# A change to a kernel

A Trainium2 kernel in Tile for eight cores. Each change is traced through the code before it is run; then its result is given, and at the end why.

## The inputs

From the reference program:

~~~python
kernel_name = 'mk_audio_tower_d2_tok_audfeat256_r4_e47ce2'
~~~

The reference program's inputs, by name, type and shape, before any split over the cores:

~~~text
x: bfloat16 [32, 512, 128]
L0_tok_kernel: bfloat16 [3, 128, 64]
L0_tok_bias: bfloat16 [64]
L0_tok_beta: bfloat16 [64]
L0_tok_moving_mean: bfloat16 [64]
L0_tok_moving_var: bfloat16 [64]
L0_attn_Q: bfloat16 [8, 32, 64]
L0_attn_K: bfloat16 [8, 32, 64]
L0_attn_VO: bfloat16 [8, 64, 64]
L0_ffn_W1: bfloat16 [64, 256]
L0_ffn_b1: bfloat16 [256]
L0_ffn_Wg: bfloat16 [256, 8]
L0_ffn_bg: bfloat16 [8]
L0_ffn_Wd: bfloat16 [8, 256, 64]
L0_ffn_bd: bfloat16 [8, 64]
L1_attn_Wq: bfloat16 [64, 64]
L1_attn_Wk: bfloat16 [64, 64]
L1_attn_Wv: bfloat16 [64, 64]
L1_attn_Wo: bfloat16 [64, 64]
L1_ffn_router_w1: bfloat16 [64, 32]
L1_ffn_router_b1: bfloat16 [32]
L1_ffn_router_w2: bfloat16 [32, 6]
L1_ffn_router_b2: bfloat16 [6]
L1_ffn_expert_w1: bfloat16 [6, 64, 64]
L1_ffn_expert_b1: bfloat16 [6, 64]
L1_ffn_expert_w2: bfloat16 [6, 64, 64]
L1_ffn_expert_b2: bfloat16 [6, 64]
L1_ffn_expert_w3: bfloat16 [6, 64, 64]
L1_ffn_expert_b3: bfloat16 [6, 64]
~~~

## The kernel

This version passes the check below.

~~~python
import contextlib
import concourse.bass as bass
import concourse.tile as tile
from concourse import mybir
F32 = mybir.dt.float32
F16 = mybir.dt.float16
BF = mybir.dt.bfloat16
OP = mybir.AluOpType
AF = mybir.ActivationFunctionType
AX = mybir.AxisListType
NB = 4
def input_shard_spec():
    return {"x": (("core_a", "core_b", "hbm"), None, None)}
def colblk(j):
    return (j % 2) * 2 + j // 2
class K:
    def __init__(self, tc, ins, outs, pools):
        self.tc, self.nc, self.out = tc, tc.nc, outs[0]
        self.ins = {n: v[tuple(slice(None) for _ in v.shape)] for n, v in ins.items()}
        self.cp, self.wp, self.pp, self.mA, self.mB, self.sp, self.vp = pools
        self.act = 0.0
        self.dve = 0.0
    def pick(self, n, half=False, bias=False):
        ca = n / 1.2 + (144 if bias else 51)
        cd = n / (1.92 if half else 0.96) + (130 if bias else 68)
        if self.act + ca < self.dve + cd:
            self.act += ca
            return True
        self.dve += cd
        return False
    def evict(self, out, in_, n, half=False):
        if self.pick(n, half):
            self.nc.scalar.copy(out=out, in_=in_)
        else:
            self.nc.vector.tensor_copy(out=out, in_=in_)
    def evict_relu(self, out, in_, n, bias):
        if self.pick(n, bias=True):
            self.nc.scalar.activation(out=out, in_=in_, func=AF.Relu, bias=bias)
        else:
            self.nc.vector.tensor_scalar(out=out, in0=in_, scalar1=bias, scalar2=0.0, op0=OP.add, op1=OP.max)
    def setup_a(self):
        nc, ins, cp, mA = self.nc, self.ins, self.cp, self.mA
        V, G, S, T = nc.vector, nc.gpsimd, nc.scalar, nc.tensor
        sy, ac = nc.sync, nc.scalar
        self.x_in = [cp.tile([128, 4, 128], BF, name=f"xin{b}") for b in range(NB)]
        kraw = cp.tile([128, 3, 64], BF, name="kraw")
        qk = cp.tile([128, 4, 64], BF, name="qkraw")
        bnr = cp.tile([128, 4, 64], BF, name="bnr")
        x = ins["x"]
        sy.dma_start(out=self.x_in[0][:], in_=x[0].rearrange("(p j) c -> p j c", j=4))
        ac.dma_start(out=kraw[:], in_=ins["L0_tok_kernel"].rearrange("k c o -> c k o"))
        for i, n in enumerate(("L0_attn_Q", "L0_attn_K")):
            (sy if i else ac).dma_start(out=qk[:, 2 * i:2 * i + 2, :], in_=ins[n].rearrange("(g h) r d -> (h r) g d", g=2))
        for i, n in enumerate(("L0_tok_bias", "L0_tok_moving_mean", "L0_tok_moving_var", "L0_tok_beta")):
            (sy if i % 2 else ac).dma_start(out=bnr[:, i, :], in_=ins[n].unsqueeze(0).to_broadcast([128, 64]))
        vo = cp.tile([128, 4, 64], BF, name="voraw")
        w1 = cp.tile([64, 256], BF, name="w1raw")
        wg = cp.tile([128, 2, 8], BF, name="wg")
        wd = cp.tile([128, 2, 8, 64], BF, name="wd")
        l1 = cp.tile([64, 4, 64], BF, name="l1raw")
        rw1 = cp.tile([64, 32], BF, name="rw1raw")
        ew1 = cp.tile([64, 6, 64], BF, name="ew1raw")
        rows = cp.tile([32, 128], BF, name="rows")
        bgr = cp.tile([128, 8], BF, name="bgr")
        bdp = cp.tile([128, 4, 64], BF, name="bdp")
        b3p = cp.tile([128, 4, 64], BF, name="b3p")
        G.memset(bdp[:], 0.0)
        G.memset(b3p[:], 0.0)
        w2 = cp.tile([128, 3, 128], BF, name="w2bd")
        w3 = cp.tile([128, 3, 128], BF, name="w3bd")
        rw2 = cp.tile([128, 8], BF, name="rw2p")
        idf = cp.tile([128, 128], F32, name="idf")
        G.memset(idf[:], 1.0)
        G.affine_select(out=idf[:], in_=idf[:], pattern=[[-1, 128]], compare_op=OP.is_equal, fill=0.0,
                        base=0, channel_multiplier=1)
        G.memset(w2[:], 0.0)
        G.memset(w3[:], 0.0)
        G.memset(rw2[:], 0.0)
        G.memset(rw2[32:33, :], -60000.0)
        G.memset(rows[:], 0.0)
        sy.dma_start(out=self.x_in[1][:], in_=x[1].rearrange("(p j) c -> p j c", j=4))
        sy.dma_start(out=vo[:], in_=ins["L0_attn_VO"].rearrange("(g h) d e -> (h d) g e", g=4))
        sy.dma_start(out=w1[:], in_=ins["L0_ffn_W1"])
        sy.dma_start(out=rows[0:2, :], in_=ins["L0_ffn_b1"].rearrange("(m p) -> m p", p=128))
        sy.dma_start(out=rows[2:5, :], in_=ins["L1_ffn_expert_b1"].rearrange("(g a) h -> g (a h)", a=2))
        sy.dma_start(out=rows[5:8, :], in_=ins["L1_ffn_expert_b2"].rearrange("(g a) h -> g (a h)", a=2))
        sy.dma_start(out=rows[8:9, 0:32], in_=ins["L1_ffn_router_b1"].unsqueeze(0))
        sy.dma_start(out=wg[:], in_=ins["L0_ffn_Wg"].rearrange("(m p) e -> p m e", p=128))
        sy.dma_start(out=bgr[:], in_=ins["L0_ffn_bg"].unsqueeze(0).to_broadcast([128, 8]))
        for j in range(4):
            sy.dma_start(out=bdp[32 * j:32 * j + 8, j, :], in_=ins["L0_ffn_bd"])
            sy.dma_start(out=b3p[32 * j:32 * j + 6, j, :], in_=ins["L1_ffn_expert_b3"])
        for m in range(2):
            sy.dma_start(out=wd[:, m], in_=ins["L0_ffn_Wd"][:, m * 128:(m + 1) * 128, :].rearrange("e p c -> p e c"))
        for i, n in enumerate(("Wq", "Wk", "Wv", "Wo")):
            sy.dma_start(out=l1[:, i, :], in_=ins["L1_attn_" + n])
        for b in range(2, NB):
            sy.dma_start(out=self.x_in[b][:], in_=x[b].rearrange("(p j) c -> p j c", j=4))
        sy.dma_start(out=rw1[:], in_=ins["L1_ffn_router_w1"])
        sy.dma_start(out=rw2[0:32, 0:6], in_=ins["L1_ffn_router_w2"])
        sy.dma_start(out=rw2[32:33, 0:6], in_=ins["L1_ffn_router_b2"].unsqueeze(0))
        sy.dma_start(out=ew1[:], in_=ins["L1_ffn_expert_w1"].rearrange("e d h -> d e h"))
        for a in range(2):
            sy.dma_start(out=w2[a * 64:(a + 1) * 64, :, a * 64:(a + 1) * 64],
                         in_=ins["L1_ffn_expert_w2"].rearrange("(g a) h f -> a h g f", a=2)[a])
            sy.dma_start(out=w3[a * 64:(a + 1) * 64, :, a * 64:(a + 1) * 64],
                         in_=ins["L1_ffn_expert_w3"].rearrange("(g a) h f -> a h g f", a=2)[a])
        idb = cp.tile([128, 128], BF, name="idb")
        idh = cp.tile([128, 128], F16, name="idh")
        V.tensor_copy(out=idb[:], in_=idf[:])
        V.tensor_copy(out=idh[:], in_=idf[:])
        cA = cp.tile([64, 128], BF, name="cA")
        cB = cp.tile([64, 128], BF, name="cB")
        V.memset(cA[:], 0.0)
        V.memset(cB[:], 0.0)
        V.tensor_scalar(out=cA[:, 0:64], in0=idf[0:64, 0:64], scalar1=-1.0 / 64, scalar2=None, op0=OP.add)
        V.tensor_copy(out=cB[:, 64:128], in_=cA[:, 0:64])
        self.mhalf = cp.tile([128, 4], F32, name="mhalf")
        G.memset(self.mhalf[:], -0.5)
        self.qpad = []
        for i in range(2):
            t_ = cp.tile([128, 8, 512], F16, name=f"qpad{i}")
            for g in range(2):
                (G if g else V).memset(t_[:, 4 * g:4 * g + 4, :], 0.0)
            self.qpad.append(t_)
        self.xh = []
        for i in range(2):
            t_ = cp.tile([128, 4, 66], F16, name=f"xh{i}")
            G.memset(t_[:, :, 64:66], 1.0)
            self.xh.append(t_)
        self.idf, self.idb, self.idh, self.cA, self.cB = idf, idb, idh, cA, cB
        kq = cp.tile([128, 3, 64], BF, name="kq")
        V.tensor_scalar(out=kq[:], in0=kraw[:], scalar1=0.0, scalar2=0.5, op0=OP.is_ge, op1=OP.subtract)
        self.kq = kq
        bnA = cp.tile([128, 64], F32, name="bnA")
        bnB = cp.tile([128, 64], F32, name="bnB")
        inv = cp.tile([128, 64], F32, name="bninv")
        V.tensor_scalar(out=inv[:], in0=bnr[:, 2, :], scalar1=1e-3, scalar2=None, op0=OP.add)
        S.activation(out=inv[:], in_=inv[:], func=AF.Sqrt)
        V.reciprocal(out=inv[:], in_=inv[:])
        V.tensor_scalar(out=bnA[:], in0=inv[:], scalar1=4.0, scalar2=None, op0=OP.mult)
        G.tensor_tensor(out=bnB[:], in0=bnr[:, 0, :], in1=bnr[:, 1, :], op=OP.subtract)
        G.tensor_tensor(out=bnB[:], in0=bnB[:], in1=inv[:], op=OP.mult)
        G.tensor_tensor(out=bnB[:], in0=bnB[:], in1=bnr[:, 3, :], op=OP.add)
        self.bnA, self.bnB = bnA, bnB
        self.off = dict(q=0, k=256, w1=512, rw1=768, ew1=896, g=1280, v=1408)
        wall = cp.tile([64, 1280], BF, name="wall")
        pt = mA.tile([64, 4, 128], BF, name="mA")
        for i in range(4):
            T.transpose(pt[:, i, :], qk[:, i, :], idb[:])
        V.tensor_copy(out=wall[:, 0:512], in_=pt[:].rearrange("p i c -> p (i c)"))
        self.wall = wall
        self.wA = cp.tile([128, 1472], F16, name="wA")
        self.wB = cp.tile([128, 1472], F16, name="wB")
        self.raw = (vo, w1, l1, rw1, ew1, rows)
        self.wg, self.wd, self.bgr, self.bdp, self.b3p = wg, wd, bgr, bdp, b3p
        self.w2, self.w3, self.rw2 = w2, w3, rw2
        for pool, wt, cm in ((self.mA, self.wA, cA), (self.mB, self.wB, cB)):
            pc = pool.tile([128, 512], F32, name="mA" if pool is self.mA else "mB")
            T.matmul(pc[:], lhsT=cm[:], rhs=wall[:, 0:512], start=True, stop=True)
            if pool is self.mA:
                V.tensor_copy(out=wt[:, 0:512], in_=pc[:])
            else:
                S.copy(out=wt[:, 0:512], in_=pc[:])
    def center(self, lo, hi, src):
        for wt, cm in ((self.wA, self.cA), (self.wB, self.cB)):
            pc = self.mB.tile([128, 512], F32, name="mB")
            self.nc.tensor.matmul(pc[:, 0:hi - lo], lhsT=cm[:], rhs=src, start=True, stop=True)
            self.evict(wt[:, lo:hi], pc[:, 0:hi - lo], hi - lo)
            yield
    def setup_b(self):
        nc, cp, mB = self.nc, self.cp, self.mB
        V, G, S, T = nc.vector, nc.gpsimd, nc.scalar, nc.tensor
        vo, w1, l1, rw1, ew1, rows = self.raw
        cA, cB, idf, idb, wall = self.cA, self.cB, self.idf, self.idb, self.wall
        self.Gp = [cp.tile([128, 4, 32], F16, name=f"Gp{i}") for i in range(2)]
        self.Gq = [cp.tile([128, 4, 32], F16, name=f"Gq{i}") for i in range(2)]
        for t_ in self.Gp + self.Gq:
            G.memset(t_[:], 0.0)
        cD = cp.tile([64, 128], BF, name="cD")
        cBD = cp.tile([128, 128], BF, name="cBD")
        G.memset(cBD[:], 0.0)
        G.tensor_copy(out=cD[:, 0:64], in_=cA[:, 0:64])
        G.tensor_copy(out=cD[:, 64:128], in_=cA[:, 0:64])
        G.tensor_copy(out=cBD[0:64, 0:64], in_=cA[:, 0:64])
        G.tensor_scalar(out=cBD[64:128, 64:128], in0=idf[64:128, 64:128], scalar1=-1.0 / 64, scalar2=None, op0=OP.add)
        yield
        vo16 = cp.tile([128, 4, 64], F16, name="vo16")
        pc = mB.tile([128, 512], F32, name="mB")
        T.matmul(pc[:, 0:256], lhsT=cBD[:], rhs=vo[:].rearrange("p g e -> p (g e)"), start=True, stop=True)
        self.evict(vo16[:].rearrange("p g e -> p (g e)"), pc[:, 0:256], 256)
        self.vo16 = vo16
        yield
        pb = mB.tile([128, 32], BF, name="mB")
        T.transpose(pb[:], rows[:], idb[0:32, 0:32])
        bcol = cp.tile([128, 9], F32, name="bcol")
        V.tensor_copy(out=bcol[:], in_=pb[:, 0:9])
        V.memset(bcol[32:33, 8:9], 1.0)
        self.bcol = bcol
        G.memset(wall[:, 768:896], 0.0)
        G.tensor_copy(out=wall[:, 512:768], in_=w1[:])
        G.tensor_copy(out=wall[:, 768:800], in_=rw1[:])
        G.tensor_copy(out=wall[:, 896:1280], in_=ew1[:].rearrange("p e h -> p (e h)"))
        yield
        yield from self.center(512, 768, wall[:, 512:768])
        r4i = cp.tile([128, 4], mybir.dt.int32, name="r4i")
        r4 = cp.tile([128, 4], F32, name="r4")
        G.iota(r4i[:], pattern=[[1, 4]], base=0, channel_multiplier=4)
        G.tensor_copy(out=r4[:], in_=r4i[:])
        G.tensor_scalar(out=r4[:], in0=r4[:], scalar1=1.0, scalar2=None, op0=OP.max)
        V.reciprocal(out=r4[:], in_=r4[:])
        rcp = mB.tile([128, 2, 256], F32, name="mB")
        rcr = cp.tile([128, 4, 128], F32, name="rcr")
        G.tensor_copy(out=rcr[:], in_=r4[:].unsqueeze(2).to_broadcast([128, 4, 128]))
        yield
        for j in range(4):
            T.matmul(rcp[:, j % 2, j // 2::2], lhsT=rcr[:, j, :], rhs=idf[:], start=True, stop=True)
        rc = cp.tile([128, 2, 256], F32, name="rc")
        self.evict(rc[:], rcp[:], 512)
        yield
        self.mask = []
        for hu in range(2):
            m0 = cp.tile([128, 2, 256], F32, name=f"mask{hu}0")
            G.affine_select(out=m0[:], in_=rc[:], pattern=[[1, 2], [2, 256]], compare_op=OP.is_ge, fill=0.0,
                            base=-hu, channel_multiplier=-2)
            m1 = cp.tile([128, 2, 128], F32, name=f"mask{hu}1")
            G.affine_select(out=m1[:], in_=rc[:, :, 128:256], pattern=[[1, 2], [2, 128]], compare_op=OP.is_ge, fill=0.0,
                            base=-hu, channel_multiplier=-2)
            self.mask.append((m0, m1))
            yield
        yield from self.center(768, 1280, wall[:, 768:1280])
        gt = cp.tile([64, 64], F16, name="gt")
        pg = mB.tile([64, 64], F32, name="mB")
        T.matmul(pg[:], lhsT=l1[:, 1, :], rhs=l1[:, 0, :], start=True, stop=True)
        self.evict(gt[:], pg[:], 64)
        yield
        wot = cp.tile([64, 64], BF, name="wot")
        pw = mB.tile([64, 64], BF, name="mB")
        T.transpose(pw[:], l1[:, 3, :], idb[0:64, 0:64])
        self.evict(wot[:], pw[:], 64)
        yield
        wh = cp.tile([64, 192], F16, name="wh")
        pg2 = mB.tile([64, 192], F32, name="mB")
        T.matmul(pg2[:, 0:128], lhsT=gt[:], rhs=cD[:], start=True, stop=True)
        T.matmul(pg2[:, 128:192], lhsT=l1[:, 2, :], rhs=wot[:], start=True, stop=True)
        self.evict(wh[:], pg2[:], 192)
        yield
        yield from self.center(1280, 1472, wh[:])
        vbd = cp.tile([128, 2, 64], F16, name="vbd")
        G.tensor_copy(out=vbd[:, 0, :], in_=self.wA[:, 1408:1472])
        G.tensor_copy(out=vbd[:, 1, :], in_=self.wB[:, 1408:1472])
        self.vbd = vbd
        self.A1 = []
        for i in range(2):
            row = []
            for hu in range(2):
                t_ = cp.tile([128, 2, 256], F16, name=f"A1_{i}{hu}")
                G.memset(t_[:, :, 0:128], 0.0)
                row.append(t_)
            self.A1.append(row)
        yield
    def ln(self, h, pool, tag, xh=None):
        nc, wp = self.nc, self.wp
        V, G, T = nc.vector, nc.gpsimd, nc.tensor
        st = wp.tile([128, 4, 6], F32, name="lnst" + tag)
        mv = wp.tile([128, 4, 2], F32, name="lnmv" + tag)
        for s in range(4):
            V.bn_stats(out=st[:, s, :], in_=h[:, s, :])
        for s in range(4):
            V.bn_aggr(out=mv[:, s, :], in_=st[:, s, :])
        self.dve += 840
        yield
        r = wp.tile([128, 4], F32, name="lnr" + tag)
        G.tensor_scalar(out=r[:], in0=mv[:, :, 1], scalar1=1e-5, scalar2=None, op0=OP.add)
        G.tensor_tensor(out=r[:], in0=r[:], in1=self.mhalf[:], op=OP.pow)
        xs = wp.tile([128, 4, 64], F16, name="xh2" + tag)
        G.tensor_tensor(out=xs[:], in0=h[:], in1=r[:].unsqueeze(2).to_broadcast([128, 4, 64]), op=OP.mult)
        if xh is not None:
            G.tensor_copy(out=xh[:, :, 0:64], in_=xs[:])
        yield
        px = self.pt([128, 2, 128], F16) if pool is None else pool.tile([128, 2, 128], F16, name="mA")
        for i in range(2):
            T.transpose(px[:, i, :], xs[:, 2 * i:2 * i + 2, :].rearrange("p a c -> p (a c)"), self.idh[:])
        return px
    def proj(self, out, w_lo, n, xT):
        T = self.nc.tensor
        T.matmul(out[:, 0:256], lhsT=self.wA[:, w_lo:w_lo + n], rhs=xT, start=True, stop=True)
        T.matmul(out[:, 256:512], lhsT=self.wB[:, w_lo:w_lo + n], rhs=xT, start=True, stop=True)
    def pre(self, b, st):
        nc, wp, mA = self.nc, self.wp, self.mA
        V, G, S, T = nc.vector, nc.gpsimd, nc.scalar, nc.tensor
        aT = wp.tile([128, 516], BF, name="aT")
        G.memset(aT[:, 512:516], 0.5)
        px = mA.tile([128, 4, 128], BF, name="mA")
        for j in range(4):
            T.transpose(px[:, j, :], self.x_in[b][:, j, :], self.idb[:])
        V.tensor_scalar(out=aT[:, 0:512].rearrange("c (p j) -> c j p", j=4), in0=px[:], scalar1=0.0, scalar2=0.5,
                        op0=OP.is_ge, op1=OP.subtract)
        self.dve += 600
        yield
        pc = mA.tile([128, 4, 64], F32, name="mA")
        for j in range(4):
            for k in range(3):
                T.matmul(pc[:, j, :], lhsT=aT[:, j + k:j + k + 509:4], rhs=self.kq[:, k, :], start=(k == 0), stop=(k == 2))
        h = wp.tile([128, 4, 64], F32, name="h0")
        V.tensor_tensor(out=h[:], in0=pc[:], in1=self.bnA[:].unsqueeze(1).to_broadcast([128, 4, 64]), op=OP.mult)
        G.tensor_tensor(out=h[:], in0=h[:], in1=self.bnB[:].unsqueeze(1).to_broadcast([128, 4, 64]), op=OP.add)
        self.dve += 335
        yield
        px = yield from self.ln(h, mA, "a", self.xh[b % 2])
        xT = wp.tile([128, 256], F16, name="xTa")
        self.evict(xT[:], px[:].rearrange("c i p -> c (i p)"), 256, True)
        yield
        qk = {}
        for g in (0, 2, 1, 3):
            pq = mA.tile([128, 512], F32, name="mA")
            self.proj(pq, g * 128, 128, xT[:])
            if g < 2 and b == 0:
                for hh in range(4):
                    r = 32 * hh
                    self.evict(self.qpad[0][r:r + 32, 4 * g + hh, :], pq[r:r + 32, :], 512)
            else:
                t_ = wp.tile([128, 512], F16, name=f"qk{g}")
                self.evict(t_[:], pq[:], 512)
                qk[g] = t_
                if g < 2:
                    for hh in range(4):
                        r = 32 * hh
                        nc.sync.dma_start(out=self.qpad[b % 2][r:r + 32, 4 * g + hh, :], in_=t_[r:r + 32, :])
            yield
        st.update(h=h, xh=self.xh[b % 2], qk=qk, qp=self.qpad[b % 2])
    def scores(self, st, pr, s, P):
        nc = self.nc
        g = pr // 2
        kT, qp = st["qk"][2 + g], st["qp"]
        c = colblk(s) * 128
        ps = self.sp.tile([128, 2, 512], F32, name="sc")
        for hh in range(2):
            nc.tensor.matmul(ps[:, hh, :], lhsT=kT[:, c:c + 128], rhs=qp[:, 2 * pr + hh, :], start=True, stop=True)
        nc.scalar.activation(out=P[:, s], in_=ps[:], func=AF.Exp, scale=0.125)
        self.act += 904
    def pair_end(self, st, pr, P):
        nc, wp = self.nc, self.wp
        V, G, S, T = nc.vector, nc.gpsimd, nc.scalar, nc.tensor
        xh = st["xh"]
        if pr == 0:
            st["cT"] = wp.tile([128, 4, 4, 128], F16, name="ctxT")
        cn = wp.tile([128, 4, 2, 64], F16, name="cn")
        for hh in range(2):
            pv = self.vp.tile([128, 4, 65], F32, name="pv")
            for j in range(4):
                c = colblk(j) * 128
                for s in range(4):
                    kk = 127 if s >= 2 else 128
                    T.matmul(pv[:, j, :], lhsT=P[0:kk, s, hh, c:c + 128], rhs=xh[0:kk, s, 0:65],
                             start=(s == 0), stop=(s == 3))
                if j == 1:
                    yield
            rs = wp.tile([128, 4], F32, name="rs")
            V.reciprocal(out=rs[:], in_=pv[:, :, 64])
            V.tensor_tensor(out=cn[:, :, hh, :], in0=pv[:, :, 0:64], in1=rs[:].unsqueeze(2).to_broadcast([128, 4, 64]),
                            op=OP.mult)
            self.dve += 335 + 100
            yield
        pt = self.mA.tile([128, 4, 128], F16, name="mA")
        for j in range(4):
            T.transpose(pt[:, j, :], cn[:, j].rearrange("p a c -> p (a c)"), self.idh[:])
        self.evict(st["cT"][:, pr], pt[:], 512, True)
    def attn_out(self, st):
        nc, wp = self.nc, self.wp
        po = self.mA.tile([128, 4, 64], F32, name="mA")
        for j in range(4):
            for pr in range(4):
                nc.tensor.matmul(po[:, j, :], lhsT=st["cT"][:, pr, j, :], rhs=self.vo16[:, pr, :],
                                 start=(pr == 0), stop=(pr == 3))
        h2 = wp.tile([128, 4, 64], F32, name="h1")
        nc.vector.tensor_tensor(out=h2[:], in0=po[:], in1=st["h"][:], op=OP.add)
        self.dve += 335
        st["h"] = h2
    def pt(self, shape, dt):
        return self.post_pool.tile(shape, dt, name=self.post_tag)
    def gateT(self, Gt):
        pg = self.pt([128, 128], F16)
        self.nc.tensor.transpose(pg[:], Gt[:].rearrange("p j e -> p (j e)"), self.idh[:])
        gT = self.wp.tile([128, 128], F16, name="gT")
        self.evict(gT[:], pg[:], 128, True)
        yield
        return gT
    def ffn0(self, b, st):
        nc, wp = self.nc, self.wp
        V, G, S, T = nc.vector, nc.gpsimd, nc.scalar, nc.tensor
        h = st["h"]
        px = yield from self.ln(h, None, "b")
        xT = wp.tile([128, 256], F16, name="xTb")
        self.evict(xT[:], px[:].rearrange("c i p -> c (i p)"), 256, True)
        yield
        H = wp.tile([128, 2, 512], F16, name="H")
        for m in range(2):
            pq = self.pt([128, 512], F32)
            self.proj(pq, self.off["w1"] + m * 128, 128, xT[:])
            S.activation(out=H[:, m, :], in_=pq[:], func=AF.Gelu, bias=self.bcol[:, m:m + 1])
            self.act += 571
            if m == 1:
                self.act += 2566
            yield
        pl = self.pt([128, 4, 8], F32)
        for j in range(4):
            c = colblk(j) * 128
            for m in range(2):
                T.matmul(pl[:, j, :], lhsT=H[:, m, c:c + 128], rhs=self.wg[:, m, :], start=(m == 0), stop=(m == 1))
        L = wp.tile([128, 4, 8], F32, name="L0")
        V.tensor_tensor(out=L[:], in0=pl[:], in1=self.bgr[:].unsqueeze(1).to_broadcast([128, 4, 8]), op=OP.add)
        mx = wp.tile([128, 4], F32, name="mx0")
        V.tensor_reduce(out=mx[:], in_=L[:], axis=AX.X, op=OP.max)
        V.tensor_tensor(out=L[:], in0=L[:], in1=mx[:].unsqueeze(2).to_broadcast([128, 4, 8]), op=OP.subtract)
        E = wp.tile([128, 4, 8], F32, name="E0")
        S.activation(out=E[:], in_=L[:], func=AF.Exp)
        self.act += 120
        yield
        Z = wp.tile([128, 4], F32, name="Z0")
        V.tensor_reduce(out=Z[:], in_=E[:], axis=AX.X, op=OP.add)
        V.reciprocal(out=Z[:], in_=Z[:])
        Gt = self.Gp[b % 2]
        Gm = wp.tile([128, 4, 8], F32, name="G0")
        G.tensor_scalar(out=Gm[:], in0=L[:], scalar1=0.0, scalar2=None, op0=OP.is_ge)
        G.tensor_tensor(out=Gt[:, :, 0:8], in0=Gm[:], in1=Z[:].unsqueeze(2).to_broadcast([128, 4, 8]), op=OP.mult)
        self.dve += 500
        yield
        gy = wp.tile([128, 4, 512], F16, name="gy")
        for j in range(4):
            c = colblk(j) * 128
            py = self.pt([128, 512], F32)
            for m in range(2):
                T.matmul(py[:], lhsT=H[:, m, c:c + 128], rhs=self.wd[:, m].rearrange("p e c -> p (e c)"),
                         start=(m == 0), stop=(m == 1))
            V.tensor_tensor(out=gy[:, j].rearrange("p (e c) -> p e c", c=64), in0=py[:].rearrange("p (e c) -> p e c", c=64),
                            in1=Gt[:, j, 0:8].unsqueeze(2).to_broadcast([128, 8, 64]), op=OP.mult)
            self.dve += 600
            yield
        gT = yield from self.gateT(Gt)
        po = self.pt([128, 4, 64], F32)
        T.matmul(po[:], lhsT=gT[:], rhs=self.bdp[:], start=True, stop=False, skip_group_check=True)
        for j in range(4):
            for e in range(8):
                T.matmul(po[:, j, :], lhsT=self.idh[:], rhs=gy[:, j, e * 64:(e + 1) * 64], start=False,
                         stop=(j == 3 and e == 7), skip_group_check=True)
        h2 = wp.tile([128, 4, 64], F32, name="h2")
        V.tensor_tensor(out=h2[:], in0=po[:], in1=h[:], op=OP.add)
        self.dve += 335
        st["h"] = h2
        yield
    def attn1(self, b, st):
        nc, wp = self.nc, self.wp
        V, G, S, T = nc.vector, nc.gpsimd, nc.scalar, nc.tensor
        h = st["h"]
        px = yield from self.ln(h, None, "b")
        xN = wp.tile([128, 256], F16, name="xN")
        self.evict(xN[:].rearrange("c (p i) -> c i p", i=2), px[:], 256, True)
        yield
        pq = self.pt([128, 512], F32)
        self.proj(pq, self.off["g"], 128, xN[:])
        qd = wp.tile([128, 512], F16, name="qd")
        self.evict(qd[:], pq[:], 512)
        yield
        pvv = self.pt([128, 2, 128], F32)
        for k in range(2):
            T.matmul(pvv[:, k, :], lhsT=xN[:, k * 128:(k + 1) * 128], rhs=self.vbd[:].rearrange("p a c -> p (a c)"),
                     start=True, stop=True)
        v = wp.tile([128, 2, 2, 64], F16, name="v1")
        self.evict(v[:].rearrange("p k a c -> p k (a c)"), pvv[:], 256)
        yield
        A0 = []
        A1 = self.A1[b % 2]
        for hu in range(2):
            r = hu * 64
            a0 = wp.tile([128, 2, 256], F16, name=f"A0_{hu}")
            pl = self.pt([128, 512], F32)
            T.matmul(pl[:], lhsT=xN[r:r + 64, 0:128], rhs=qd[r:r + 64, :], start=True, stop=True)
            V.scalar_tensor_tensor(out=a0[:].rearrange("p a b -> p (a b)"), in0=pl[:], scalar=0.0,
                                   in1=self.mask[hu][0][:].rearrange("p a b -> p (a b)"), op0=OP.max, op1=OP.mult)
            self.dve += 600
            A0.append(a0)
            yield
            pl2 = self.pt([128, 2, 128], F32)
            T.matmul(pl2[:], lhsT=xN[r:r + 64, 128:256], rhs=qd[r:r + 64, :].rearrange("c (a b) -> c a b", a=2)[:, :, 128:256],
                     start=True, stop=True)
            V.scalar_tensor_tensor(out=A1[hu][:, :, 128:256], in0=pl2[:], scalar=0.0,
                                   in1=self.mask[hu][1][:], op0=OP.max, op1=OP.mult)
            self.dve += 335
            yield
        po = self.pt([128, 4, 64], F32)
        for j in range(4):
            f, i = j % 2, j // 2
            n = 0
            for hu in range(2):
                for k in range(2):
                    A = A0[hu] if k == 0 else A1[hu]
                    T.matmul(po[:, j, :], lhsT=A[:, f, i::2], rhs=v[:, k, hu, :], start=(n == 0), stop=(n == 3))
                    n += 1
        h2 = wp.tile([128, 4, 64], F32, name="h3")
        V.tensor_tensor(out=h2[:], in0=po[:], in1=h[:], op=OP.add)
        self.dve += 335
        st["h"] = h2
        yield
    def ffn1(self, b, st, out):
        nc, wp = self.nc, self.wp
        V, G, S, T = nc.vector, nc.gpsimd, nc.scalar, nc.tensor
        h = st["h"]
        px = yield from self.ln(h, None, "b")
        xT = wp.tile([128, 256], F16, name="xTb")
        self.evict(xT[:], px[:].rearrange("c i p -> c (i p)"), 256, True)
        yield
        rh = wp.tile([128, 512], F16, name="rh")
        pq = self.pt([128, 512], F32)
        self.proj(pq, self.off["rw1"], 128, xT[:])
        self.evict_relu(rh[:], pq[:], 512, self.bcol[:, 8:9])
        yield
        pl = self.pt([128, 4, 8], F32)
        for j in range(4):
            c = colblk(j) * 128
            T.matmul(pl[:, j, :], lhsT=rh[:, c:c + 128], rhs=self.rw2[:], start=True, stop=True)
        m8 = wp.tile([128, 4, 8], F32, name="m8")
        for s in range(4):
            V.max(out=m8[:, s, :], in_=pl[:, s, :])
        D = wp.tile([128, 4, 8], F32, name="D1")
        V.tensor_tensor(out=D[:], in0=pl[:], in1=m8[:, :, 0:1].to_broadcast([128, 4, 8]), op=OP.subtract)
        self.dve += 400
        yield
        d2 = wp.tile([128, 4], F32, name="d2")
        G.tensor_tensor(out=d2[:], in0=m8[:, :, 1], in1=m8[:, :, 0], op=OP.subtract)
        E = wp.tile([128, 4, 8], F32, name="E1")
        S.activation(out=E[:], in_=D[:], func=AF.Exp)
        e2 = wp.tile([128, 4], F32, name="e2")
        S.activation(out=e2[:], in_=d2[:], func=AF.Exp)
        self.act += 220
        yield
        h1 = wp.tile([128, 3, 512], BF, name="h1x")
        h2 = wp.tile([128, 3, 512], BF, name="h2x")
        for g in range(3):
            pq = self.pt([128, 512], F32)
            self.proj(pq, self.off["ew1"] + g * 128, 128, xT[:])
            self.evict_relu(h1[:, g], pq[:], 512, self.bcol[:, 2 + g:3 + g])
            yield
        Z = wp.tile([128, 4], F32, name="Z1")
        V.tensor_reduce(out=Z[:], in_=E[:], axis=AX.X, op=OP.add)
        V.reciprocal(out=Z[:], in_=Z[:])
        dp = wp.tile([128, 4], F32, name="dp")
        G.tensor_scalar(out=dp[:], in0=e2[:], scalar1=-1.0, scalar2=1.0, op0=OP.mult, op1=OP.add)
        G.tensor_tensor(out=dp[:], in0=dp[:], in1=Z[:], op=OP.mult)
        wdt = wp.tile([128, 4], F32, name="wdt")
        S.activation(out=wdt[:], in_=dp[:], func=AF.Tanh, scale=0.5)
        self.dve += 200
        self.act += 100
        yield
        w2 = wp.tile([128, 4], F32, name="w2t")
        G.tensor_scalar(out=w2[:], in0=wdt[:], scalar1=-0.5, scalar2=0.5, op0=OP.mult, op1=OP.add)
        Ga = wp.tile([128, 4, 8], F32, name="Ga")
        Gb = wp.tile([128, 4, 8], F32, name="Gb")
        G.tensor_scalar(out=Ga[:], in0=D[:], scalar1=0.0, scalar2=None, op0=OP.is_ge)
        G.tensor_tensor(out=Ga[:], in0=Ga[:], in1=wdt[:].unsqueeze(2).to_broadcast([128, 4, 8]), op=OP.mult)
        V.tensor_tensor(out=Gb[:], in0=D[:], in1=d2[:].unsqueeze(2).to_broadcast([128, 4, 8]), op=OP.is_ge)
        G.tensor_tensor(out=Gb[:], in0=Gb[:], in1=w2[:].unsqueeze(2).to_broadcast([128, 4, 8]), op=OP.mult)
        G.tensor_tensor(out=self.Gq[b % 2][:, :, 0:8], in0=Ga[:], in1=Gb[:], op=OP.add)
        self.dve += 100
        yield
        for g in range(3):
            pq = self.pt([128, 512], F32)
            T.matmul(pq[:], lhsT=self.w2[:, g, :], rhs=h1[:, g, :], start=True, stop=True)
            self.evict_relu(h2[:, g], pq[:], 512, self.bcol[:, 5 + g:6 + g])
            yield
        gy = wp.tile([128, 4, 384], BF, name="gy2")
        for j in range(4):
            c = colblk(j) * 128
            py = self.pt([128, 384], F32)
            for g in range(3):
                T.matmul(py[:, g * 128:(g + 1) * 128], lhsT=h2[:, g, c:c + 128], rhs=self.w3[:, g, :],
                         start=True, stop=True)
            V.tensor_tensor(out=gy[:, j].rearrange("p (e c) -> p e c", c=64), in0=py[:].rearrange("p (e c) -> p e c", c=64),
                            in1=self.Gq[b % 2][:, j, 0:6].unsqueeze(2).to_broadcast([128, 6, 64]), op=OP.mult)
            self.dve += 465
            yield
        gT = yield from self.gateT(self.Gq[b % 2])
        po = self.pt([128, 4, 64], F32)
        T.matmul(po[:], lhsT=gT[:], rhs=self.b3p[:], start=True, stop=False, skip_group_check=True)
        for j in range(4):
            for e in range(6):
                T.matmul(po[:, j, :], lhsT=self.idb[:], rhs=gy[:, j, e * 64:(e + 1) * 64], start=False,
                         stop=(j == 3 and e == 5), skip_group_check=True)
        V.tensor_tensor(out=out, in0=po[:], in1=h[:], op=OP.add)
        self.dve += 335
        yield
    def post(self, b, st, mine, done):
        yield from self.ffn0(b, st)
        yield from self.attn1(b, st)
        yield from self.ffn1(b, st, mine[:])
        done(b)
def kernel(tc, ins, outs):
    nc = tc.nc
    with (
        tc.sbuf_pool(name="const", bufs=1) as cp,
        tc.sbuf_pool(name="work", bufs=2) as wp,
        tc.sbuf_pool(name="pbuf", bufs=3) as pp,
        tc.psum_pool(name="mAp", bufs=1) as mA,
        tc.psum_pool(name="mBp", bufs=2) as mB,
        contextlib.ExitStack() as es,
    ):
        every = [cp.tile([128, 8, 256], BF, name=f"every{b}") for b in range(NB)]
        mine = [cp.tile([128, 4, 64], BF, name=f"mine{b}") for b in range(NB)]
        with tc.collective(replica_groups=[list(range(8))], shared_outs=[e[:] for e in every], sems=NB) as cc:
            sp = es.enter_context(tc.psum_pool(name="scp", bufs=2))
            vp = es.enter_context(tc.psum_pool(name="pvp", bufs=1))
            k = K(tc, ins, outs, (cp, wp, pp, mA, mB, sp, vp))
            k.post_pool, k.post_tag = mB, "mB"
            out = outs[0][:, :, :].rearrange("(r b) t c -> b r t c", b=NB)
            def done(b):
                cc.remote_dma_broadcast_einops(every[b][:], mine[b][:].rearrange("p j c -> p (j c)"),
                                               remote_sem=cc.sems[b], repeat="R p f -> S p R f")
            def store(b):
                cc.wait_inc(cc.sems[b], 16, acquire=[every[b][:]])
                nc.sync.dma_start(out=out[b][:, 0:508, :].rearrange("r (p j) c -> p r (j c)", j=4), in_=every[b][0:127])
                nc.scalar.dma_start(out=out[b][:, 508:510, :].rearrange("r j c -> r (j c)").unsqueeze(0),
                                    in_=every[b][127:128, :, 0:128])
            def run(g, n=10 ** 9):
                for _ in range(n):
                    try:
                        next(g)
                    except StopIteration:
                        return False
                return True
            k.setup_a()
            st = [dict() for _ in range(NB)]
            run(k.pre(0, st[0]))
            side = [k.setup_b()]
            pend = None
            for b in range(NB):
                nxt = k.pre(b + 1, st[b + 1]) if b + 1 < NB else None
                for pr in range(4):
                    P = pp.tile([128, 4, 2, 512], BF, name="P")
                    for s in range(4):
                        k.scores(st[b], pr, s, P)
                        if pend is not None:
                            if not run(pend[0], 1):
                                if pend[1] is not None:
                                    pend[1]()
                                pend = None
                        if nxt is not None and (pr, s) >= (0, 3):
                            run(nxt, 1)
                        for _ in range(2):
                            while side and not run(side[0], 1):
                                side.pop(0)
                    if pend is not None:
                        run(pend[0])
                        if pend[1] is not None:
                            pend[1]()
                        pend = None
                    fin = None
                    if pr == 3:
                        def fin(b=b):
                            k.attn_out(st[b])
                            side.append(k.post(b, st[b], mine[b], done))
                    pend = (k.pair_end(st[b], pr, P), fin)
                if nxt is not None:
                    run(nxt)
            run(pend[0])
            pend[1]()
            k.act = k.dve = max(k.act, k.dve)
            es.close()
            with tc.psum_pool(name="late", bufs=5, reuse_waits="tile") as late:
                k.post_pool, k.post_tag = late, "lt"
                while side:
                    for g in list(side):
                        if not run(g, 1):
                            side.remove(g)
            for b in range(NB):
                store(b)
~~~

## The check

Each version is built for the chip and then run in the instruction-level simulator with its race detector on. The run must end, and the outputs must be finite and agree with the reference within bounds. A version can fail by a data race, a semaphore race, a deadlock, NaN or inf, wrong values, a read of memory that it has not written, or a refusal by the build. The simulator fills memory that was never written with NaN and refuses most reads of bytes that still belong to an earlier tile. Tile gives a tile its slot at its first write; tiles of one tag take their slots in the order in which the code first writes them, while other ready work may be reordered; a deadlock over slots is found when the kernel is built.

## Change 1, to the kernel above

~~~diff
--- before.py
+++ after.py
@@ -18,6 +18,7 @@
         self.tc, self.nc, self.out = tc, tc.nc, outs[0]
         self.ins = {n: v[tuple(slice(None) for _ in v.shape)] for n, v in ins.items()}
         self.cp, self.wp, self.pp, self.mA, self.mB, self.sp, self.vp = pools
+        self.phase = 1
         self.act = 0.0
         self.dve = 0.0
     def pick(self, n, half=False, bias=False):
@@ -277,7 +278,8 @@
         G.tensor_tensor(out=xs[:], in0=h[:], in1=r[:].unsqueeze(2).to_broadcast([128, 4, 64]), op=OP.mult)
         if xh is not None:
             G.tensor_copy(out=xh[:, :, 0:64], in_=xs[:])
-        yield
+        for _ in range(3):
+            yield
         px = self.pt([128, 2, 128], F16) if pool is None else pool.tile([128, 2, 128], F16, name="mA")
         for i in range(2):
             T.transpose(px[:, i, :], xs[:, 2 * i:2 * i + 2, :].rearrange("p a c -> p (a c)"), self.idh[:])
@@ -395,14 +397,17 @@
         self.evict(xT[:], px[:].rearrange("c i p -> c (i p)"), 256, True)
         yield
         H = wp.tile([128, 2, 512], F16, name="H")
+        if self.phase == 1:
+            pw = self.sp.tile([128, 2, 512], F32, name="sc")
+            pqs = [pw[:, 0, :], pw[:, 1, :]]
+        else:
+            pqs = [self.pt([128, 512], F32)[:], self.pt([128, 512], F32)[:]]
         for m in range(2):
-            pq = self.pt([128, 512], F32)
-            self.proj(pq, self.off["w1"] + m * 128, 128, xT[:])
-            S.activation(out=H[:, m, :], in_=pq[:], func=AF.Gelu, bias=self.bcol[:, m:m + 1])
-            self.act += 571
-            if m == 1:
-                self.act += 2566
-            yield
+            self.proj(pqs[m], self.off["w1"] + m * 128, 128, xT[:])
+        for m in range(2):
+            S.activation(out=H[:, m, :], in_=pqs[m], func=AF.Gelu, bias=self.bcol[:, m:m + 1])
+        self.act += 1142 + 2566
+        yield
         pl = self.pt([128, 4, 8], F32)
         for j in range(4):
             c = colblk(j) * 128
@@ -601,14 +606,14 @@
         tc.sbuf_pool(name="work", bufs=2) as wp,
         tc.sbuf_pool(name="pbuf", bufs=3) as pp,
         tc.psum_pool(name="mAp", bufs=1) as mA,
-        tc.psum_pool(name="mBp", bufs=2) as mB,
+        tc.psum_pool(name="mBp", bufs=1) as mB,
         contextlib.ExitStack() as es,
     ):
         every = [cp.tile([128, 8, 256], BF, name=f"every{b}") for b in range(NB)]
         mine = [cp.tile([128, 4, 64], BF, name=f"mine{b}") for b in range(NB)]
         with tc.collective(replica_groups=[list(range(8))], shared_outs=[e[:] for e in every], sems=NB) as cc:
             sp = es.enter_context(tc.psum_pool(name="scp", bufs=2))
-            vp = es.enter_context(tc.psum_pool(name="pvp", bufs=1))
+            vp = es.enter_context(tc.psum_pool(name="pvp", bufs=2))
             k = K(tc, ins, outs, (cp, wp, pp, mA, mB, sp, vp))
             k.post_pool, k.post_tag = mB, "mB"
             out = outs[0][:, :, :].rearrange("(r b) t c -> b r t c", b=NB)
@@ -627,45 +632,47 @@
                     except StopIteration:
                         return False
                 return True
-            k.setup_a()
-            st = [dict() for _ in range(NB)]
-            run(k.pre(0, st[0]))
-            side = [k.setup_b()]
-            pend = None
-            for b in range(NB):
-                nxt = k.pre(b + 1, st[b + 1]) if b + 1 < NB else None
-                for pr in range(4):
-                    P = pp.tile([128, 4, 2, 512], BF, name="P")
-                    for s in range(4):
-                        k.scores(st[b], pr, s, P)
-                        if pend is not None:
-                            if not run(pend[0], 1):
-                                if pend[1] is not None:
-                                    pend[1]()
-                                pend = None
-                        if nxt is not None and (pr, s) >= (0, 3):
-                            run(nxt, 1)
-                        for _ in range(2):
+            eng = {mybir.EngineType.PE, mybir.EngineType.DVE, mybir.EngineType.Activation, mybir.EngineType.Pool}
+            with tc.manual_schedule(engines=eng):
+                k.setup_a()
+                st = [dict() for _ in range(NB)]
+                run(k.pre(0, st[0]))
+                side = [k.setup_b()]
+                pend = None
+                for b in range(NB):
+                    nxt = k.pre(b + 1, st[b + 1]) if b + 1 < NB else None
+                    for pr in range(4):
+                        P = pp.tile([128, 4, 2, 512], BF, name="P")
+                        for s in range(4):
+                            k.scores(st[b], pr, s, P)
+                            if pend is not None:
+                                if not run(pend[0], 1):
+                                    if pend[1] is not None:
+                                        pend[1]()
+                                    pend = None
+                            if nxt is not None and pr >= 1:
+                                run(nxt, 1)
                             while side and not run(side[0], 1):
                                 side.pop(0)
-                    if pend is not None:
-                        run(pend[0])
-                        if pend[1] is not None:
-                            pend[1]()
-                        pend = None
-                    fin = None
-                    if pr == 3:
-                        def fin(b=b):
-                            k.attn_out(st[b])
-                            side.append(k.post(b, st[b], mine[b], done))
-                    pend = (k.pair_end(st[b], pr, P), fin)
-                if nxt is not None:
-                    run(nxt)
-            run(pend[0])
-            pend[1]()
+                        if pend is not None:
+                            run(pend[0])
+                            if pend[1] is not None:
+                                pend[1]()
+                            pend = None
+                        fin = None
+                        if pr == 3:
+                            def fin(b=b):
+                                k.attn_out(st[b])
+                                side.append(k.post(b, st[b], mine[b], done))
+                        pend = (k.pair_end(st[b], pr, P), fin)
+                    if nxt is not None:
+                        run(nxt)
+                run(pend[0])
+                pend[1]()
             k.act = k.dve = max(k.act, k.dve)
             es.close()
-            with tc.psum_pool(name="late", bufs=5, reuse_waits="tile") as late:
+            k.phase = 2
+            with tc.psum_pool(name="late", bufs=6, reuse_waits="tile") as late, tc.manual_schedule(engines=eng):
                 k.post_pool, k.post_tag = late, "lt"
                 while side:
                     for g in list(side):
~~~

### Trace

1. The diff, hunk by hunk.
 - `self.phase = 1` in `__init__`.
 - `ln`: the single `yield` before the transpose becomes three, for tags "a" and "b".
 - `ffn0`: the two per-m `pq` tiles become either one `sc` tile (two banks) from `sp` or two `pt` tiles. One yield replaces two.
 - Pools: `mBp` goes from 2 to 1 buffer, `pvp` from 1 to 2.
 - Main loop: wrapped in `tc.manual_schedule(engines=eng)` over PE, DVE, Activation and Pool. `nxt` runs at `pr >= 1`. `side` gets one step per `s` where it got two.
 - Late phase: `k.phase = 2`, `late` has 6 buffers, and manual scheduling applies there too.

2. PSUM banks. Phase 1: `mA` 1, `mB` 1, `sc` 2 x 4 KiB = 4 banks, `pv` 2 (each `[128, 4, 65]` F32 is 1040 bytes, one bank). The sum is 8 of 8. Late: `mA` 1, `mB` 1, `late` 6, again 8. The space closes exactly.

3. Legality of the new `ffn0` operands. `pqs[0]` is `pw[:, 0, :]`, 512 fp32, one 2 KiB bank. `proj` writes columns 0:256 and then 256:512 with `start=True, stop=True`. The second start clears bits but not data, as the Trainium skill says of PSUM (Partial Sum Buffer), and the first half is already finished. Gelu reads PSUM on ScalarE into SBUF `H`, which is legal. Both halves of `H` are written before `pl` reads them. This closes.

4. Does one `mB` buffer cause a cycle in phase 1? Only `side[0]` uses `mB` there. In `setup_b` each tile (`pc`, `pb`, `pg`, `pw`, `pg2`) is written and evicted before the next yield. `rcp` is declared before a yield but first written after it, with no other `mB` tile written in between. In `post`, each `pt` tile is filled and drained inside one step, for example `pl`, then `L`, before the yield. The `sc` tile `pw` is also filled and drained in one step, between two `scores` calls. The `pv` tiles live across a yield, but only `pend` writes that tag, in sequence. No cycle here.

5. Is `setup_b` finished before its products are used, now at one step per slot? Number the slots 1 to 64 over (b, pr, s). Its yields: 1 for `cBD`, 1 `vo16`, 1 `bcol`, 2 center, 1 `rcr`, 1 `rc`, 2 masks, 2 center, 1 `gt`, 1 `wot`, 1 `wh`, 2 center, 1 `A1`. That is 17, so slots 1 to 17, and slot 18 pops it. `attn_out(0)` reads `vo16`. It runs from `fin` when the pair_end of b=0, pr=3 ends. `pair_end` has 4 yields, so the four slots of b=1, pr=0 use them up, and `run(pend[0])` after slot 20 finishes it. `vo16` dates from slot 2. This closes.

6. How long is `post` now? `ffn0`: `ln` gives 1 + 3 yields, `xT` 1, `H` 1, `E` 1, `Gt` 1, `gy` 4, `gateT` 1, `h2` 1, total 14. `attn1`: `ln` 4, `xN` 1, `qd` 1, `v` 1, the `hu` loop 4, `h3` 1, total 12. `ffn1`: `ln` 4, `xT` 1, `rh` 1, `D` 1, `E` 1, `h1x` 3, `wdt` 1, `Gq` 1, `h2x` 3, `gy` 4, `gateT` 1, output 1, total 22. The sum is 48 steps.

7. When do the posts run? `post(0)` is appended after slot 20, so it takes slots 21 to 64: 44 steps of 48. `post(1)` is appended after slot 36, `post(2)` after slot 52, `post(3)` after the loop. The loop only ever advances `side[0]`. So at the end of the loop `post(1)` and `post(2)` have run no step at all. In the old loop, two steps per slot and a shorter `post` (13 + 10 + 20 = 43 yields) finish one post in about 22 slots from slot 21. There `post(1)` was well past `ffn0` by slot 64.

8. Which tiles bridge from attention to post? `attn_out` writes `h2 = wp.tile([128, 4, 64], F32, name="h1")` and puts it in `st["h"]`. Its last reader is in `ffn0`'s closing step: `V.tensor_tensor(out=h2[:], in0=po[:], in1=h[:], op=OP.add)`. `wp` has `bufs=2`, so the tag `h1` has two slots.
 - b=0: written after slot 20, slot one; last read in step 14 of `post(0)`, slot 34.
 - b=1: written after slot 36, slot two.
 - b=2: written after slot 52; slot one is free since slot 34, so it proceeds.
 - b=3: written by `pend[1]()` after slot 64. Slot one holds b=2's tile, slot two holds b=1's. Both posts are unstarted.

9. Can the fourth `h1` write wait for a release that comes in time? The write is `nc.vector.tensor_tensor(out=h2[:], ...)` on DVE. The release of b=1's tile needs the `bn_stats` reads of `post(1)` and its closing add, all on DVE, written only in the `late` loop. The first with-block places DVE under `manual_schedule`, and the second does too; the late code follows the first block. DVE keeps the code's order, so the fourth `h1` write stands ahead of the very reads that would free its slot. Another engine running ahead cannot help, since the missing reads are on DVE itself. This is a closed cycle with no timing in it.

10. Remaining places. `h0` for b+2 is written in b+1 at `pr >= 1`, after `attn_out(b)` at the end of pr=0; no cycle. `lnmv` in the late round-robin: the third tile's DVE write waits on a Pool read of the first one's `mv`, which does not depend on that DVE write; it clears. `phase` is read when `ffn0` executes, so no closed `sp` is touched after `es.close()`.

11. Weighing. Banks, operands and the new `sc` use hold. The reduced drain rate of `side` leaves two unread `h1` tiles in a two-slot tag when the fourth is written, with DVE order fixed by the code. That cycle is certain on every schedule and met when slots are assigned at build. The forecast is a deadlock.

Verdict before the run: it deadlocks (chance of passing: 5 in 100).

### Result

The version deadlocked.

~~~text
concourse.bass_interp.DeadlockException: Deadlock detected!
Tile h1_1996 (needed by I-1997, InstTensorTensor from kernel.py::379) is waiting for a slot of tag 'h1' (without tag= or offset=, a tile's tag is its name) of pool 'work' (bufs=2); all of that tag's slots are held by h1_1246, h1_1668.
If the tiles on a line above must be live at the same time, raise bufs= for their tag or give some of them another tag.
Core 0, ins I-2033, InstBNStats from kernel.py::269 deadlocked waiting for instruction I-1997, InstTensorTensor from kernel.py::379 to complete in instruction I-2033
Core 0, ins I-2034, InstBNStats from kernel.py::269 deadlocked waiting for instruction I-1997, InstTensorTensor from kernel.py::379 to complete in instruction I-2034
Core 0, ins I-2034, InstBNStats from kernel.py::269 deadlocked waiting for instruction I-2033, InstBNStats from kernel.py::269 to start in instruction I-2034
Core 0, ins I-2035, InstBNStats from kernel.py::269 deadlocked waiting for instruction I-2034, InstBNStats from kernel.py::269 to start in instruction I-2035
Core 0, ins I-2037, InstBNStatsAggregate from kernel.py::271 deadlocked waiting for instruction I-2033, InstBNStats from kernel.py::269 to complete in instruction I-2037
Core 0, ins I-2037, InstBNStatsAggregate from kernel.py::271 deadlocked waiting for instruction I-2036, InstBNStats from kernel.py::269 to start in instruction I-2037
Core 0, ins I-2038, InstBNStatsAggregate from kernel.py::271 deadlocked wai
~~~

## Trying a fix

Steps 7 to 9 found this fault. h1_1996, written by I-1997, is the b=3 tile; h1_1246 and h1_1668 hold both slots for b=1 and b=2. The deleted `for _ in range(2):` set it off; the repair must restore that drain rate.

~~~diff
--- before.py
+++ after.py
@@ -653,6 +653,7 @@
                             if nxt is not None and pr >= 1:
                                 run(nxt, 1)
-                            while side and not run(side[0], 1):
-                                side.pop(0)
+                            for _ in range(2):
+                                while side and not run(side[0], 1):
+                                    side.pop(0)
                         if pend is not None:
                             run(pend[0])
~~~

Two steps per slot finish `post(0)` in slot 44 and give `post(1)` 40 steps by slot 64, past its last `h1` read at step 14. A third `h1` slot alone would leave three posts in lockstep over the two-slot tag `H`. Here only posts 2 and 3 write `H` late; `post(1)` has 8 steps left on other tags. PSUM stays at 8 banks. A race that the deadlock hid is the main risk. Chance of passing: 88 in 100.

The patched version passed the check.

The run confirms that the restored drain rate removes the deadlock and that no race was hidden behind it; the patched version was not run on a chip. The patch cures the fault and gives up only the change's one step of `side` per `s`. "the repair must restore that drain rate" is too strong: a third slot for `h1`, with a late loop that runs the posts one after another, would also meet the slot counts, though that was not run. More slots for `h1` and `H` alone would not do. With posts 1, 2 and 3 in lockstep, the two-slot tags `gy` and `h2` would jam as well, and `self.Gp[b % 2]` is one buffer for posts 1 and 3: step 8 of `post(3)` would overwrite it before `post(1)` reads it from step 9 on. That a third `h1` slot alone jams `H` was not run.

## Why change 1 failed

A tag's new tile can be written only into a slot whose old tile has had its last read. Inside a region `manual_schedule` keeps DVE in code order, so a write that needs a slot cannot wait for a DVE read that the region's code places behind a DVE instruction that needs the written tile. The message gives the first half; the `with` line over the late loop gives the second. The `bn_stats` from I-2033 on wait for I-1997 to complete, so they read b=3's tile and belong to `post(3)`. The closing add of `post(1)`, which would free a slot, comes behind them in the late loop's DVE order. The cycle closes through them, whether or not DVE's order also runs from the first block into the second.

Before the change, two steps per slot through 43-yield posts carried `post(1)` past `ffn0` before b=3 wrote `h1`.

On a chip. The build stops while the instructions are being ordered, so no program exists and nothing reaches a chip.

The trace in hindsight. The forecast was right, by the true cause. Steps 7 to 9 decided it; the counts 17, 48, 43 and 44 recompute.

Step 4 is false in "Only `side[0]` uses `mB` there": `setup_a` also writes one `mB` tile and copies it out at once, which is harmless.

Step 9 is false in "all on DVE": `ln` also reads `h` on Pool, in `G.tensor_tensor(out=xs[:], in0=h[:]`. The closing add on DVE alone still closes the cycle. The step's claim that the fourth write holds back every late DVE read is not borne out: I-2033 is not shown waiting for an earlier DVE instruction to start, which suggests that the first `bn_stats` of posts 1 and 2 were not held.

Step 10 missed the `H` tag, which three unstarted posts in lockstep would likely jam next, and the buffers picked by `b % 2`, which posts 1 and 3 would share at the same time. In the patched version only two posts write `H` in the late loop.

To carry over. When a change slows how often deferred generators advance, or fixes engine order with `manual_schedule`, count per tag how many tiles written before the deferred code still await its reads, and compare that with `bufs`. Repeat the count for tags that several generators hold at once in a round-robin loop, and for buffers that the code rotates by hand, where an overlap gives wrong values and no deadlock.
